# A change to a kernel

A Trainium2 kernel in raw Bass. Each change is traced through the code before it is run; then its result is given, and at the end why.

## The inputs

From the reference program:

~~~python
kernel_name = 'mk_flamingo_gated_d4_seqx_r4_ddd3a8'
~~~

The reference program's inputs, by name, type and shape:

~~~text
x: float32 [4, 512, 256]
ctx_512: float32 [4, 64, 128]
g_xattn: float32 [4]
g_ffn: float32 [4]
L0_xattn_Wk: float32 [256, 256]
L0_xattn_bk: float32 [256]
L0_xattn_Wq: float32 [256, 256]
L0_xattn_bq: float32 [256]
L0_xattn_Wv: float32 [256, 256]
L0_xattn_bv: float32 [256]
L0_xattn_Wck: float32 [128, 256]
L0_xattn_bck: float32 [256]
L0_xattn_Wcq: float32 [256, 256]
L0_xattn_bcq: float32 [256]
L0_xattn_Wcv: float32 [128, 256]
L0_xattn_bcv: float32 [256]
L0_xattn_Wp: float32 [256, 256]
L0_xattn_bp: float32 [256]
L0_ffn_W_fc: float32 [1024, 256]
L0_ffn_b_fc: float32 [1024]
L0_ffn_A_fc: float32 [16, 256]
L0_ffn_B_fc: float32 [1024, 16]
L0_ffn_W_proj: float32 [256, 1024]
L0_ffn_b_proj: float32 [256]
L0_ffn_A_proj: float32 [16, 1024]
L0_ffn_B_proj: float32 [256, 16]
L1_xattn_Wq: float32 [256, 256]
L1_xattn_Wkv: float32 [512, 128]
L1_xattn_Wo: float32 [256, 256]
L1_ffn_W_in: float32 [256, 1024]
L1_ffn_b_in: float32 [1024]
L1_ffn_W_out: float32 [1024, 256]
L1_ffn_b_out: float32 [256]
L2_xattn_Wq: float32 [256, 256]
L2_xattn_bq: float32 [256]
L2_xattn_Wk: float32 [128, 256]
L2_xattn_bk: float32 [256]
L2_xattn_Wv: float32 [128, 256]
L2_xattn_bv: float32 [256]
L2_ffn_w_g: float32 [256, 8]
L2_ffn_c_fc: float32 [8, 256, 1024]
L2_ffn_c_proj: float32 [8, 1024, 256]
L3_xattn_ln1_g: float32 [256]
L3_xattn_ln1_b: float32 [256]
L3_xattn_ln2_g: float32 [256]
L3_xattn_ln2_b: float32 [256]
L3_xattn_a1_wq: float32 [16, 256, 32]
L3_xattn_a1_wk: float32 [16, 256, 32]
L3_xattn_a1_wv: float32 [16, 256, 32]
L3_xattn_a1_li1_w: float32 [512, 256]
L3_xattn_a1_li1_b: float32 [256]
L3_xattn_a1_lnx_g: float32 [256]
L3_xattn_a1_lnx_b: float32 [256]
L3_xattn_a1_lny_g: float32 [256]
L3_xattn_a1_lny_b: float32 [256]
L3_xattn_a1_ln3_g: float32 [256]
L3_xattn_a1_ln3_b: float32 [256]
L3_xattn_a1_li2_w: float32 [256, 1024]
L3_xattn_a1_li2_b: float32 [1024]
L3_xattn_a1_li3_w: float32 [1024, 256]
L3_xattn_a1_li3_b: float32 [256]
L3_xattn_a2_wq: float32 [16, 256, 32]
L3_xattn_a2_wk: float32 [16, 128, 32]
L3_xattn_a2_wv: float32 [16, 128, 32]
L3_xattn_a2_li1_w: float32 [512, 256]
L3_xattn_a2_li1_b: float32 [256]
L3_xattn_a2_lnx_g: float32 [256]
L3_xattn_a2_lnx_b: float32 [256]
L3_xattn_a2_lny_g: float32 [128]
L3_xattn_a2_lny_b: float32 [128]
L3_xattn_a2_ln3_g: float32 [256]
L3_xattn_a2_ln3_b: float32 [256]
L3_xattn_a2_li2_w: float32 [256, 1024]
L3_xattn_a2_li2_b: float32 [1024]
L3_xattn_a2_li3_w: float32 [1024, 256]
L3_xattn_a2_li3_b: float32 [256]
L3_ffn_gate_w: float32 [16, 256]
L3_ffn_gate_bias: float32 [16]
L3_ffn_gate_proj: float32 [16, 352, 256]
L3_ffn_up_proj: float32 [16, 352, 256]
L3_ffn_down_proj: float32 [16, 256, 352]
L3_ffn_shared_gate_w: float32 [704, 256]
L3_ffn_shared_up_w: float32 [704, 256]
L3_ffn_shared_down_w: float32 [256, 704]
~~~

## The kernel

This version passes the check below. Parts that the changes do not touch are left out, as marked.

~~~python
import concourse.bass as bass
from concourse import mybir
from contextlib import ExitStack
F32 = mybir.dt.float32
U32 = mybir.dt.uint32
BF16 = mybir.dt.bfloat16
ALU = mybir.AluOpType
ACT = mybir.ActivationFunctionType
AX, AXY = mybir.AxisListType.X, mybir.AxisListType.XY
RMAX = bass.bass_isa.ReduceOp.max
P = 128
B, T, C = 4, 512, 256
QT = T // P
NT = B * QT
KC = C // P
TC, CC = 64, 128
H = 16
FF = 4 * C
FC = FF // P
# ... lines 20 to 24 left out
E2, CAP = 8, 640
# ... lines 26 to 28 left out
EPS = 1e-5
ROUND = 12582912.0
NEG = -1e30
PACKS = {
    "w0a": dict(wq=2 * 512, wk=2 * 512, wv=2 * 256, wcq=2 * 256, wck=256, wcv=256, wp=2 * 256,
                bq=4, bk=4, bcq=2, bck=2),
# ... lines 35 to 44 left out
ROWS = ["b0v", "b0cv", "b0p", "b0proj", "b1out", "b2v", "ln1g", "ln1b", "ln2g", "ln2b",
        "a1li1b", "a1li3b", "a2li1b", "a2li3b"]
NROWS = len(ROWS) * C + E3
# ... lines 48 to 55 left out
def width(pack):
    return sum(PACKS[pack].values())
def program(nc, x_in, ctxT_in, ctx_in, gates_in, packs_in, lora_in, rows_in, e2_in, e3_in,
            slots2, yslots2, slots3, yslots3, out):
    ctx = ExitStack()
    with ctx:
        def sems(stage, names):
            return dict(**{n: ctx.enter_context(nc.semaphore(f"{stage}_{n}")) for n in names.split()})
        LAY, at = {}, 0
# ... lines 65 to 71 stand in the diff
                   ("more", 1024)]
        for name, n in regions:
            LAY[name] = (at, n)
            at += n
        arena = ctx.enter_context(nc.sbuf_tensor("arena", [P, at], F32))
# ... lines 77 to 87 left out
        def region(name, off=0, n=None):
            a, size = LAY[name]
            n = size - off if n is None else n
            assert off + n <= at - a
            return arena[:, a + off:a + off + n]
        def view(name, pattern, start=0, cols=None, **k):
            return region(name, start, cols).rearrange(pattern, **k)
        PS = ctx.enter_context(nc.psum_tensor("PS", [P, 8, 512], F32))
        X = view("X", "p (t c) -> p t c", c=C)
        XN = view("V", "p (t c) -> p t c", 0, NT * C, c=C)
        XNT = view("V", "p (k n) -> p k n", 0, KC * NT * P, k=KC)
        ident = region("ident")
        ones = region("ones")
        small = region("small")
        tg = region("tgate")
        xn = view("xn", "p (t c) -> p t c", c=C)
        xT = view("xT", "p (k n) -> p k n", k=KC)
        xT2 = view("Pr", "p (k n) -> p k n", 2 * T, KC * T, k=KC)
        qT = view("qT", "p (k n) -> p k n", n=T)
        kT = view("kT", "p (k n) -> p k n", n=T)
        hT = arena[:, LAY["qT"][0]:LAY["qT"][0] + FC * T].rearrange("p (k n) -> p k n", n=T)
        PRB = [region("yT", i * 512, 512) for i in range(6)]
        BYLEN = {4: region("y", 0, 4 * 512), 3: region("PT", 0, 4 * 384), 2: region("more", 0, 4 * 256),
                 1: region("PT", 4 * 384, 4 * 128)}
        L3ROWS = 6 * C
        turned2 = region("rows", L3ROWS, 4 * 256)
        xn_of = [xn, view("rows", "p (t c) -> p t c", L3ROWS + 4 * C, QT * C, c=C)]
        row = {n: region("rows", i * C, C) for i, n in enumerate(ROWS)}
        gbias = region("rows", len(ROWS) * C, E3)
        def pack_views(names, start, name):
            off = start
            res = {}
            for pk in names:
                d = {}
                for k, n in PACKS[pk].items():
                    d[k] = region(name, off, n)
                    off += n
                res[pk] = dict(**d)
# ... lines 126 to 132 stand in the diff
        win = region("Pr", 0, 2 * FF)
        def kv_views(name, off, d):
            nch, heads = H * d // P, P // (2 * d)
            w = T + H * d
            both = region(name, off, B * w).rearrange("p (b w) -> p b w", b=B)
            kb = both[:, :, 0:T].rearrange("p b (c h n) -> p c b h n", c=nch, h=heads)
            vb = both[:, :, T:w].rearrange("p b (r e) -> p b r e", r=H // 2)
            return dict(k=kb, v=vb, d=d, nch=nch, heads=heads), off + B * w
# ... lines 141 to 143 left out
        def narrow(bank):
            half_ = B * TC
            return (lambda c: PS[:, bank, c * half_:(c + 1) * half_],
                    lambda b: PS[:, bank + 1 + b // 2, b % 2 * H * D0:(b % 2 + 1) * H * D0])
        for kv in (kv0, kv1):
# ... lines 149 to 158 left out
        ctxdup = region("ctx", 0, B * 2 * TC).rearrange("p (b j n) -> p b j n", b=B, j=2)
        ctxT = region("ctx", B * 2 * TC, B * TC)
        so = [0]
        def scratch(n):
            so[0] += n
            assert so[0] <= LAY["small"][1], so[0]
            return small[:, so[0] - n:so[0]]
        stats = scratch(QT * 6)
        mv = scratch(QT * 2)
        rstd = scratch(QT)
        varp = scratch(QT)
        nmax = scratch(64)
        rsum = scratch(64)
        rrec = scratch(64)
        amax = scratch(16)
        mhalf = scratch(4)
        em = scratch(2)
        parity = scratch(2)
        group16 = scratch(4)
        group32 = scratch(2)
        nothing = scratch(1)
        bqm = scratch(8)
        bk0 = scratch(2)
        carrier = scratch(1)
        cround = scratch(1)
        wcomb = scratch(NT * NX3)
# ... lines 185 to 190 stand in the diff
        xf = sems("features", "xn_ready xT_psum xT_act xT_dve")
        N_L01, N_D, N_E, N_F, N_CTX, N_G, N_H = 0, 12, 16, 20, 24, 25, 49
        J_D, J_E, J_F, J_G, J_H = 12, 16, 20, 24, 40
        class Chain:
            def __init__(self, eng, sem, base=0, it=None, per=0):
                self.eng, self.sem, self.base, self.it, self.per, self.n = eng, sem, base, it, per, 0
            def value(self, n):
                return self.base + (n if self.it is None else self.it * self.per + n)
            def mark(self, ins):
                ins.then_inc(self.sem, 1)
                self.n += 1
                return self.n
            def wait(self, n):
                self.eng.wait_ge(self.sem, self.value(n))
            def link(self, ins):
                self.wait(self.mark(ins))
            def close(self):
                assert self.it is None or self.n == self.per, f"{self.sem}: {self.n} steps, {self.per} said"
            def after(self, iterations=1):
                return self.base + self.n * iterations
        def dve_stats(src, tiles):
            nc.vector.memset(carrier, 0.0)
            for t in tiles:
                last = nc.vector.bn_stats(stats[:, 6 * t:6 * t + 6], src(t))
            return last
        def dve_norm(ch, it, src, dst, n=QT, first=0):
            v = nc.vector
            ch.link(dve_stats(src, range(first, n)))
            v.memset(carrier, 0.0)
            for t in range(n):
                last = v.bn_aggr(mv[:, 2 * t:2 * t + 2], stats[:, 6 * t:6 * t + 6])
            ch.link(last)
            v.tensor_scalar(varp[:, 0:n], mv3[:, 0:n, 1], EPS, None, ALU.add).then_inc(norm["var"], 1)
            v.wait_ge(norm["rstd"], it + 1)
            for t in range(n):
                last = v.tensor_scalar(dst(t), src(t), mv[:, 2 * t:2 * t + 1], rstd[:, t:t + 1],
                                       ALU.subtract, ALU.mult)
            return last
        def pool_norm(pool, it, n=QT):
            pool.wait_ge(norm["var"], it + 1)
            nc.gpsimd.tensor_tensor(rstd[:, 0:n], varp[:, 0:n], mhalf[:, 0:n], ALU.pow).then_inc(norm["rstd"], 1)
        def dve_moments(ch, j, src):
            ch.link(dve_stats(src, range(QT)))
            if j:
                nc.vector.wait_ge(xf["xn_ready"], j)
# ... lines 236 to 239 left out
            nc.vector.tensor_scalar(varp, mv3[:, :, 1], EPS, None, ALU.add).then_inc(norm["var"], 1)
        def pool_normed(pool, j, src, dst):
            pool_norm(pool, j)
            pool.wait_ge(norm["rstd"], j + 1)
# ... lines 244 to 247 left out
        def pe_to_features(src, nchunk, bank0):
            last = []
            for c in range(nchunk):
                for t in range(QT):
                    ins = nc.tensor.transpose(PS[:, bank0 + c, t * P:(t + 1) * P],
                                              src[:, t, c * P:(c + 1) * P], ident)
                last.append(ins)
            return last
        def pe_turn_x(pe, j, src, bank=6):
# ... lines 257 to 259 left out
        def pe_x_here(pe, j):
            pe.wait_ge(xf["xT_act"], j + 1)
            pe.wait_ge(xf["xT_dve"], j + 1)
        def pe_features(pe, j):
            pe_turn_x(pe, j, xn)
            pe_x_here(pe, j)
# ... lines 266 to 272 left out
        def act_context_values(act, s, kv):
            for b in range(B):
                act.wait_ge(s["kv_psum"], kv["v_here"](b))
                src = kv["v_at"](b).rearrange("p (r j e) -> p r j e", j=2, e=kv["d"])
                vb = kv["v"][:, b].rearrange("p r (j e) -> p r j e", j=2)
# ... lines 278 to 280 left out
        def dve_context(v, s, kv, bk, bv, tmp, ch, values=True):
            for c in range(kv["nch"]):
                v.wait_ge(s["kv_psum"], kv["k_here"](c))
                src = kv["k_at"](c).rearrange("p (b n) -> p b n", b=B)
# ... lines 285 to 291 left out
            for b in range(B if values else 0):
                v.wait_ge(s["kv_psum"], kv["v_here"](b))
                src = kv["v_at"](b)
                if bv is not None:
                    t = tmp[:, b * H * kv["d"]:(b + 1) * H * kv["d"]]
                    ch.link(nc.vector.tensor_tensor(t, src, bv, ALU.add))
                    src = t
                vb = kv["v"][:, b].rearrange("p r (j e) -> p r j e", j=2)
# ... lines 300 to 315 left out
        def turned(kt, causal):
            lo, hi = span(kt, causal)
            n = (hi - lo) // P
            home = turned2 if n == 2 and causal else BYLEN[n]
            return home.rearrange("p (h q) -> p h q", h=4)
# ... lines 321 to 324 left out
        def head_of(cfg, g, hh):
            c, turn = chunk_of(cfg, g)
            strip = (0, 2, 1, 3)[hh]
            rows = slice(64 * (strip // 2), 64 * (strip // 2) + 64)
# ... lines 329 to 394 left out
                        ins = nc.tensor.matmul(PS[:, cfg["bank"]["v"] + i % 2, 0:nv], cfg["xkv"][:, k, c * P:(c + 1) * P],
                                               cfg["wv"][:, k * nv:(k + 1) * nv], start=k == 0, stop=k == KC - 1)
# ... lines 397 to 399 left out
                        ins = nc.tensor.matmul(PS[:, cfg["bank"][what] + i % 2, :], w, src[:, k, :], start=k == 0, stop=k == KC - 1)
# ... lines 401 to 442 left out
            def scores(n, hhs):
                g, t = steps[n]
                w = widths(t, cfg["causal"])[1]
                for hh in hhs:
                    if n >= 1:
                        pe.wait_ge(s["probs"], tally(cfg, it, "probs", (n - 1) * 4 + hh + 1))
                    q, k, _ = head_of(cfg, g, hh)
                    ins = nc.tensor.matmul(PS[:, hh, 0:w], q[:, t * P:(t + 1) * P], k[:, 0:w],
                                           start=True, stop=not cfg["causal"])
                    if not cfg["causal"]:
                        ins.then_inc(s["scores"], 1)
                if cfg["causal"]:
                    for hh in hhs:
                        nc.tensor.matmul(PS[:, hh, t * P:w], ident16[:, :], causal16[:, :], start=False, stop=True
                                         ).then_inc(s["scores"], 1)
# ... lines 458 to 535 left out
        def dve_self(v, s, it, cfg, ch, between=None):
# ... lines 537 to 585 left out
                        nc.vector.tensor_copy(cfg["shares"].rearrange("p (n e) -> p n e", e=cfg["d"]),
                                              share.unsqueeze(2).to_broadcast([P, T // cfg["d"], cfg["d"]])
                                              ).then_inc(s["rrec"], 1)
# ... lines 589 to 610 left out
                    ins = nc.tensor.matmul(PS[:, cfg["bank"] + c, :], cfg["wq"][:, k * H * d + c * P:k * H * d + (c + 1) * P],
                                           xT[:, k, :], start=k == 0, stop=k == KC - 1)
# ... lines 613 to 731 left out
            nc.vector.tensor_reduce(rsum[:, folded:], region("Pr", last, 1024).rearrange("p (h n) -> p h n", n=TC),
                                    AX, ALU.add)
# ... lines 734 to 767 left out
        def dve_join(v, s, it, b, gate, ch, biased=None):
# ... lines 769 to 777 left out
        def dve_residual(v, s, it, b, bank0, gate, bias, ch, src=None):
# ... lines 779 to 832 left out
        def plain_copy_act():
            nc.scalar.activation(xT[:, 0, :], PS[:, 6, :], ACT.Copy).then_inc(xf["xT_act"], 1)
        def plain_copy_dve():
            nc.vector.tensor_copy(xT[:, 1, :], PS[:, 7, :]).then_inc(xf["xT_dve"], 1)
        def XT(j):
            return j * KC + KC
# ... lines 839 to 858 left out
            nc.tensor.matmul(PS[:, 3, 0:8], region("shift"), b0qk, start=True, stop=True).then_inc(cst["shifted"], 1)
# ... lines 860 to 862 left out
            nc.vector.tensor_scalar(bqm[:, 0:4:2], w0["bq"][:, 0:4:2], D0 ** -0.5, None, ALU.mult)
            nc.vector.tensor_scalar(bqm[:, 1:4:2], bqm[:, 4:6], D0 ** -0.5, None, ALU.mult)
            nc.vector.tensor_tensor(bk0, w0["bk"][:, 0:4:2], bqm[:, 6:8], ALU.add).then_inc(cst["masks"], 1)
# ... lines 866 to 877 left out
        odd3 = arena[:, LAY["kv"][0] + o3:LAY["kv"][0] + o3 + 4 * T].rearrange("p (c n) -> p c n", c=4)
# ... lines 879 to 884 left out
        def v0_on_dve(t, bank):
            of = PS[:, bank, 0:C].rearrange("p (h x e) -> p h x e", x=2, e=D0)
            bias = row["b0v"].rearrange("p (h x e) -> p h x e", x=2, e=D0)
# ... lines 888 to 919 left out
        dve_step = sems("dve", "step")["step"]
        done = sems("done", "stages")["stages"]
        STAGE = {n: i + 1 for i, n in enumerate("l01 l1ffn l2a route2 l2moe l3a route3".split())}
        sd = sems("l1ffn", "win_psum win_act win_dve amax amax_all scale xq_act xq h_psum h hq_act hq out_psum "
                           "used")
# ... lines 925 to 999 left out
        def dve_scale(v, i, ch):
# ... lines 1001 to 1005 left out
            nc.vector.reciprocal(ax[:, c + 3:c + 4], ax[:, c + 2:c + 3]).then_inc(sd["scale"], 1)
        def dve_l1ffn(v, base):
            s = sd
            v.memset(scratch(1), 0.0).then_inc(s["h"], 4)
# ... lines 1010 to 1012 left out
            with v.Fori(0, B) as b:
                ch = Chain(v, dve_step, base, b, 3)
                dve_norm(ch, N_D + b, lambda t: X[:, bass.ds(b * QT + t, 1), :].rearrange("p a c -> p (a c)"),
                         lambda t: xn[:, t, :]).then_inc(xf["xn_ready"], 1)
                v.wait_ge(xf["xn_ready"], b + (J_D + 1))
                ch.link(nc.vector.tensor_reduce(ax[:, bass.ds(b, 1)], xn, AXY, ALU.max, apply_absolute_value=True))
                v.wait_ge(xf["xT_psum"], XT(b + J_D))
                nc.vector.tensor_copy(XNT[:, 1, rows_of(b)], PS[:, 7, :]).then_inc(xf["xT_dve"], 1)
# ... lines 1021 to 1041 left out
            ch = Chain(v, dve_step, ch.after(B))
            dve_scale(v, 1, ch)
            for b in range(B + 1):
                for f in range(FC + 1) if b < B else ():
                    if f < FC:
                        v.wait_ge(s["hq_act"], b * FC + f + 1)
                        mark = ch.mark(nc.vector.tensor_scalar(hT[:, f, :], hT[:, f, :], ROUND, 32767.0,
                                                               ALU.subtract, ALU.min))
                    if f > 0:
                        ch.wait(mark if f == FC else mark - 1)
                        nc.vector.tensor_scalar(hT[:, f - 1, :], hT[:, f - 1, :], -32768.0, ax[:, 14:15],
                                                ALU.max, ALU.mult).then_inc(s["hq"], 1)
                if b > 0:
                    m = b - 1
                    for i in range(2):
                        v.wait_ge(s["out_psum"], m * 2 + i + 1)
                        prod = PS[:, OUT1[m % 2] + 2 * i:OUT1[m % 2] + 2 * i + 2, 0:C]
# ... lines 1059 to 1163 stand in the diff
        sr = sems("route", "lg lg_psum")
        s2m = sems("l2moe", "masks rank_psum diff ediff slots scattered x0 x1 xT_psum xT copied y0_stored y1_stored "
                   "first wa wb act_in hidden o_psum")
        s3m = sems("l3moe", "sig index chosen rank_psum slots scattered x0 x1 x2 w0 w1 w2 xT_psum xT copied "
                   "y0_stored y1_stored y2_stored gathered0 gathered1 gathered2 gathered3" + MOE_SEMS)
# ... lines 1169 to 1178 stand in the diff
        def pe_logits(pe, cfg):
            e = cfg["e"]
            def product(b):
                pe.wait_ge(xf["xT_act"], cfg["j0"] + b + 1)
                pe.wait_ge(xf["xT_dve"], cfg["j0"] + b + 1)
                if b >= 2:
                    pe.wait_ge(sr["lg"], cfg["r0"] + b - 1)
                for t in range(QT):
                    for k in range(KC):
                        ins = nc.tensor.matmul(PS[:, 4 + b % 2, t * e:(t + 1) * e], cfg["xts"][b][:, k, t * P:(t + 1) * P],
                                               cfg["w"][:, k * e:(k + 1) * e], start=k == 0, stop=k == KC - 1)
                ins.then_inc(sr["lg_psum"], 1)
            for b in range(B):
                pe.wait_ge(xf["xn_ready"], cfg["j0"] + b + 1)
                for ins in pe_to_features(cfg["keep"][:, b * QT:(b + 1) * QT, :], KC, (6, 2)[b % 2]):
                    ins.then_inc(xf["xT_psum"], 1)
                if b > 0:
                    product(b - 1)
            product(B - 1)
        def act_logits(act, cfg):
            for b in range(B):
                act.wait_ge(xf["xT_psum"], XT(cfg["j0"] + b))
                if b >= 2:
                    act.wait_ge(sr["lg_psum"], cfg["r0"] + b - 1)
                nc.scalar.activation(cfg["xts"][b][:, 0, :], PS[:, (6, 2)[b % 2], :], ACT.Copy).then_inc(xf["xT_act"], 1)
        def dve_logits(v, base, cfg):
            ch = Chain(v, dve_step, base)
            e = cfg["e"]
            for b in range(B + 1):
                if b < B:
                    dve_norm(ch, cfg["n0"] + b, lambda t: X[:, b * QT + t, :], lambda t: cfg["keep"][:, b * QT + t, :]
                             ).then_inc(xf["xn_ready"], 1)
                if b > 0:
                    m = b - 1
                    v.wait_ge(xf["xT_psum"], XT(cfg["j0"] + m))
                    if m >= 2:
                        v.wait_ge(sr["lg_psum"], cfg["r0"] + m - 1)
                    nc.vector.tensor_copy(cfg["xts"][m][:, 1, :], PS[:, (7, 3)[m % 2], :]).then_inc(xf["xT_dve"], 1)
                    if m >= 1:
                        copy_logits(v, cfg, m - 1)
            copy_logits(v, cfg, B - 1)
            v.wait_ge(sr["lg"], cfg["r0"] + B)
            return ch.after()
        def copy_logits(v, cfg, b):
            n = QT * cfg["e"]
            v.wait_ge(sr["lg_psum"], cfg["r0"] + b + 1)
            nc.vector.tensor_copy(cfg["lg"][:, b * n:(b + 1) * n], PS[:, 4 + b % 2, 0:n]).then_inc(sr["lg"], 1)
        def pool_logits(pool, cfg):
            for b in range(B):
                pool_norm(pool, cfg["n0"] + b)
        def dve_rank(ch, val, rank, e, n=NT):
# ... lines 1230 to 1246 left out
        lg2 = region("PT", 0, NT * E2)
        lg3 = region("PT", 0, NT * E3)
        chosen3 = temps[:, 4096 - NT * E3:]
        def dve_route2(v, base):
# ... lines 1251 to 1293 left out
            spare = temp(nseg)
# ... lines 1295 to 1316 left out
        def dve_route3(v, base):
# ... lines 1318 to 1350 left out
            wk = wcomb[:, 0:TOPK3 * NT].rearrange("p (k t) -> p k t", k=TOPK3)
# ... lines 1352 to 1716 left out
                nc.vector.tensor_copy(xsT3[i].rearrange("p k n -> p (k n)"), PS[:, 6, :]).then_inc(s["xT"], 1)
# ... lines 1718 to 1947 left out
            def scaled(name, stage, b, src, dst):
                n = N3(name, b)
                pool_norm(pool, n)
                pool.wait_ge(norm["rstd"], n + 1)
                for t in range(QT):
                    ins = g.tensor_scalar(dst[:, t, :], src(t), mv[:, 2 * t:2 * t + 1], rstd[:, t:t + 1],
                                          ALU.subtract, ALU.mult)
                ins.then_inc(xf["xn_ready"], 1)
# ... lines 1956 to 1997 left out
        def dve_l3a(v, base):
            ch = Chain(v, dve_step, base)
            V = nc.vector
            def affine(b, stage, src, g):
                dve_moments(ch, J3(stage, b), src)
                to = x1s[b % 2]
# ... lines 2004 to 2007 left out
            def affine_end(name, b, bb):
                to = x1s[b % 2]
# ... lines 2010 to 2014 left out
            def first(b):
                affine(b, 0, lambda t: X[:, b * QT + t, :], row["ln1g"])
# ... lines 2017 to 2019 left out
            def second(b):
                affine(b, 2, tiles_of(x1s[b % 2]), row["ln2g"])
# ... lines 2022 to 2033 left out
            def joined(stage, b):
                s, it = (sf, B + X3(stage // 2, b)) if stage % 2 else (so_, 2 * B + X3(stage // 2, b))
                to = x1s[b % 2] if stage % 2 else xns[b % 2]
# ... lines 2037 to 2057 left out
            def shift(b, t):
                dve_cross_shift(v, sc_, b + 2 * B, t, ch)
# ... lines 2060 to 2135 left out
            v.memset(scratch(1), 0.0).then_inc(done, 1)
# ... lines 2137 to 2145 left out
        def _(sp):
            sp.dma_start(X, x_in.rearrange("(t p) c -> p t c", p=P)).then_inc(ld["x"], 16)
            n = width("w0a")
            sp.dma_start(region("wa", 0, n), packs_in["w0a"]).then_inc(ld["w0a"], 16)
            sp.dma_start(region("ctx"), ctxT_in).then_inc(ld["ctx"], 16)
            every = rows_in.rearrange("a n -> (a n)")
            sp.dma_start(region("rows", 0, L3ROWS), every[0:L3ROWS].partition_broadcast(P)).then_inc(ld["small"], 16)
            sp.dma_start(region("gates"), gates_in.rearrange("a n -> (a n)").partition_broadcast(P)).then_inc(ld["small"], 16)
            sp.dma_start(lora, lora_in).then_inc(ld["small"], 16)
            sp.dma_start(region("wa", n + width("w0f"), width("w1a")), packs_in["w1a"]).then_inc(ld["w1a"], 16)
            sp.dma_start(region("wa", n, width("w0f")), packs_in["w0f"]).then_inc(ld["w0f"], 16)
            sp.dma_start(region("wf", 0, width("w1f")), packs_in["w1f"]).then_inc(ld["w1f"], 16)
            sp.wait_ge(cst["ready"], 1)
            sp.dma_start(slots2[0:S2, :].rearrange("(t p) c -> p t c", p=P),
                         zeros[:, :].unsqueeze(1).to_broadcast([P, S2 // P, C])).then_inc(ld["zeroed"], 16)
            sp.dma_start(yslots2[S2:S2 + P, :], zeros[:, :]).then_inc(ld["zeroed"], 16)
# ... lines 2162 to 2170 stand in the diff
                off += width(name)
# ... lines 2172 to 2177 stand in the diff
            sp_moe3(sp)
            for q in range(B):
                sp.wait_ge(s3m["acc"], 4 + 2 * NT + (q + 1) * TOPK3)
                sp.dma_start(out[q * T:(q + 1) * T, :].rearrange("(t p) c -> p t c", p=P), X[:, q * QT:(q + 1) * QT, :]
# ... lines 2182 to 2184 left out
        def _(pool):
            g = nc.gpsimd
            n = [0]
            def link(ins):
                n[0] += 1
                ins.then_inc(cst["step"], 1)
                pool.wait_ge(cst["step"], n[0])
# ... lines 2192 to 2220 left out
            def quantise_w1():
                pool.wait_ge(sq["w1scale"], 1)
                for i, w in enumerate((w1f["winT"], w1f["wout"])):
                    for f in range(0, FC, 2):
                        wf = w[:, f * C:(f + 2) * C].rearrange("p (f c) -> p f c", f=2)
                        inv, sc = (aw[:, o + 8 * i + f:o + 8 * i + f + 2].unsqueeze(2).to_broadcast([P, 2, C])
# ... lines 2227 to 2235 left out
            def scaled(stage, b):
                pool_normed(pool, J01(stage, b), lambda t: X[:, b * QT + t, :], xn_of[b % 2])
            def biased(stage, b):
                if stage < 2:
                    pool.wait_ge(xf["xn_ready"], J01(stage, b) + 1)
                    xr = X[:, b * QT:(b + 1) * QT, :]
                    nc.gpsimd.tensor_tensor(xr, xr, row[("b0p", "b0proj")[stage]].unsqueeze(1).to_broadcast([P, QT, C]),
                                            ALU.add).then_inc(norm["biased"], 1)
            def folded(stage, b, tiles):
                pool_cross(pool, sc_, X01(stage, b), tiles, folds)
            for a in range(0, B, 2):
                if a == 0:
# ... lines 2248 to 2250 left out
                    for to, of in ((wq0, w0["wq"]), (wk0, w0["wk"])):
                        to = to.rearrange("p (k h x e) -> p k h x e", k=4, h=4, x=2)
                        of = of.rearrange("p (k x h s) -> p k x h s", k=4, x=2, h=4)
# ... lines 2254 to 2273 left out
                normed(2, a + 1)
                folded(1, a, range(2, QT))
                folded(1, a + 1, range(2))
                if a + 2 < B:
# ... lines 2278 to 2286 stand in the diff
            pool_logits(pool, logits3())
            pool_moe3(pool)
        @block.tensor
        def _(pe):
# ... lines 2291 to 2298 left out
            pe_context(pe, s0k, kv0, w0["wck"], w0["wcv"], ctxT, lambda b: ctxdup[:, b].rearrange("p j n -> p (j n)"), w0_here)
# ... lines 2300 to 2302 left out
            pe_x_here(pe, J01(0, 0))
# ... lines 2304 to 2314 left out
            for a in range(0, B, 2):
# ... lines 2316 to 2360 left out
                pe_x_here(pe, J01(2, a + 1))
# ... lines 2362 to 2366 left out
                pe_cross_turns(pe, sc_, X01(1, a + 1), c1c, a + 1)
                if a + 2 < B:
                    turn_x(0, a + 2)
                pe_cross_values(pe, sc_, X01(1, a + 1), c1c, a + 1)
# ... lines 2371 to 2377 stand in the diff
            nc.tensor.matmul(PS[:, 1, 0:2 * NT * E2], ones, masks, start=True, stop=True
                             ).then_inc(s2m["rank_psum"], 1)
            pe.wait_ge(done, STAGE["route2"])
            pe_context3(pe)
# ... lines 2382 to 2385 left out
            pe_logits(pe, logits3())
# ... lines 2387 to 2390 left out
            pe.wait_ge(done, STAGE["route3"])
# ... lines 2392 to 2395 left out
        def _(act):
            act.wait_ge(ld["small"], 48)
            nc.scalar.activation(tg, region("gates"), ACT.Tanh).then_inc(gate_ready, 1)
            def turned_x(stage, b):
                act.wait_ge(xf["xT_psum"], XT(J01(stage, b)))
# ... lines 2401 to 2405 left out
            for a in range(0, B, 2):
# ... lines 2407 to 2421 left out
                for b in (a, a + 1):
                    act_cross_q(act, sc_, X01(1, b), c1c)
                    act_cross_probs(act, sc_, X01(1, b))
                    if b == a:
                        turned_x(2, a + 1)
                    elif a + 2 < B:
                        turned_x(0, a + 2)
# ... lines 2429 to 2435 stand in the diff
            act_moe2(act)
            act.wait_ge(ld["w3a"], 16)
            act.wait_ge(ld["w3b"], 16)
            act_l3a(act)
            act_logits(act, logits3())
# ... lines 2441 to 2446 left out
        def _(v):
            ch = Chain(v, dve_step)
            def moments(stage, b):
                dve_moments(ch, J01(stage, b), lambda t: X[:, b * QT + t, :])
            def turned_x(stage, b):
                v.wait_ge(xf["xT_psum"], XT(J01(stage, b)))
# ... lines 2453 to 2463 left out
            v.wait_ge(ld["small"], 48)
# ... lines 2465 to 2470 left out
            def widest(i):
# ... lines 2472 to 2476 left out
                if i:
                    v.memset(carrier, 0.0).then_inc(sq["amax"], 1)
            def widest_w1(i):
# ... lines 2480 to 2484 left out
                if i:
                    ch.link(nc.vector.tensor_scalar(aw[:, 16:32], aw[:, 0:16], 1e-8, 1.0 / 127.0, ALU.max, ALU.mult))
                    nc.vector.reciprocal(aw[:, 32:48], aw[:, 16:32]).then_inc(sq["w1scale"], 1)
            def quantise_w0(step):
# ... lines 2489 to 2493 left out
                w, inv, sc = (w0f["wfc"], w0f["wproj"])[i], amax[:, 8 + i:9 + i], amax[:, 4 + i:5 + i]
                first, second = ((inv, ROUND), (ROUND, 127.0), (-128.0, sc))[op]
# ... lines 2496 to 2502 left out
            def shift(stage, b, t):
                dve_cross_shift(v, sc_, X01(stage, b), t, ch)
            for a in range(0, B, 2):
# ... lines 2506 to 2555 left out
                shift(1, a + 1, 0)
                joined(2, a)
                shift(1, a + 1, 1)
                if a + 2 < B:
                    moments(0, a + 2)
                shift(1, a + 1, 2)
                shift(1, a + 1, 3)
                dve_cross_shares(v, sc_, X01(1, a + 1), c1c, ch, folds)
                if a + 2 < B:
                    turned_x(0, a + 2)
                dve_cross_y(v, sc_, X01(1, a + 1), c1c, ch)
            joined(2, B - 1)
            v.memset(scratch(1), 0.0).then_inc(done, 1)
# ... lines 2569 to 2575 stand in the diff
            base = dve_l3a(v, base)
            base = dve_logits(v, base, logits3())
            base = dve_route3(v, base)
            dve_shared3(v, 0)
            dve_moe3(v)
            dve_shared3(v, 1)
            dve_combine3(v)
def kernel(**inputs):
# ... lines 2584 to 2596 left out
    def heads(w):
        return w.transpose(1, 0, 2).reshape(w.shape[1], -1)
# ... lines 2599 to 2622 left out
    rows = [x0["bv"], x0["bcv"], x0["bp"], f0["b_proj"], f1["b_out"], x2["bv"], x3["ln1_g"], x3["ln1_b"],
            x3["ln2_g"], x3["ln2_b"], x3["a1_li1_b"], x3["a1_li3_b"], x3["a2_li1_b"], x3["a2_li3_b"], f3["gate_bias"]]
    ctx = a["ctx_512"]
    ctxT = ctx.transpose(2, 0, 1)
# ... lines 2627 to 2648 left out
    scratch = [nc.dram_tensor(name, (n, C), F32, kind="Internal").ap()
# ... lines 2650 to 2656 left out
~~~

## The check

Each version is built for the chip and then run in the instruction-level simulator with its race detector on. The run must end, and the outputs must be finite and agree with the reference within bounds. A version can fail by a data race, a semaphore race, a deadlock, NaN or inf, wrong values, a read of memory that it has not written, or a refusal by the build. The simulator fills memory that was never written with NaN and refuses most reads of bytes that still belong to an earlier tile.

## Change 1, to the kernel above

~~~diff
--- before.py
+++ after.py
@@ -65,7 +65,7 @@
         regions = [("X", NT * C), ("rows", NROWS),
                    ("ident", P), ("ones", P), ("causal", P), ("later", P), ("upto", P), ("shift", P), ("ctx", 3 * B * TC),
                    ("in16", 8), ("in64", 2), ("lower", E3 * E3), ("gates", 8),
-                   ("tgate", 8), ("small", 860),
+                   ("tgate", 8), ("small", 924),
                    ("qT", 4 * T), ("kT", 4 * T), ("V", QT * 512), ("y", QT * 512), ("spare", 1024),
                    ("xn", QT * C), ("xT", KC * T), ("yT", KC * T), ("Pr", 2 * 1024), ("PT", 2 * 1024),
                    ("kv", 10368), ("wa", width("w0a") + width("w0f") + width("w1a")), ("wf", 2 * 2048 + FC),
@@ -126,7 +126,8 @@
             return res
         W = pack_views(["w0a", "w0f", "w1a"], 0, "wa")
         W.update(pack_views(["w1f"], 0, "wf"))
-        W.update(pack_views(["w2a"], 0, "kv"))
+        W.update(pack_views(["w2a"], L3ROWS, "rows"))
+        assert L3ROWS + width("w2a") <= LAY["rows"][1]
         W3_OFF = width("w2a") + 64
         W.update(pack_views(["w3a", "w3b", "w3g"], W3_OFF, "kv"))
         KV3_OFF = W3_OFF + width("w3a") + width("w3b") + width("w3g")
@@ -185,6 +186,7 @@
         aw = scratch(3 * 16)
         ax = scratch(16)
         mv3 = mv.rearrange("p (t k) -> p t k", k=2)
+        mv_of, varp_of, rstd_of = ([scratch(QT * k) for _ in range(B)] for k in (2, 1, 1))
         ld = sems("ld", "zeroed x ctx small w0a w0f w1a w1f w2a w3a w3b w3g stored ctx3 rows")
         cst = sems("const", "step ready masks shifted packed")
         norm = sems("norm", "var rstd biased")
@@ -1059,105 +1061,266 @@
                         xt = X[:, m * QT + 2 * i:m * QT + 2 * i + 2, :]
                         ch.link(nc.vector.scalar_tensor_tensor(out=xt, in0=prod, scalar=tg[:, 5:6], in1=xt,
                                                                op0=ALU.mult, op1=ALU.add))
-            v.memset(scratch(1), 0.0).then_inc(done, 1)
+                    if m == B - 1:
+                        v.memset(scratch(1), 0.0).then_inc(done, 1)
+                    dve_moments2(ch, m)
             return ch.after()
-        s2 = sems("l2a", "kv_psum kv q_psum q vb scores shifted probs pT_psum pT heads")
+        s2 = sems("l2a", "kv_psum kv q_psum q added scores shifted probs pT_psum pT heads")
         w2 = W["w2a"]
         k2T = region("spare", 0, KC * B * TC).rearrange("p (c n) -> p c n", c=KC)
-        v2b = region("spare", KC * B * TC, C + 1)
-        v2 = region("Pr", 512, B * (C + 1)).rearrange("p (b e) -> p b e", b=B)
-        p2, pT2 = region("Pr", 0, QT * TC), region("PT", 0, QT * TC)
+        v2 = region("Pr", 512, B * C).rearrange("p (b e) -> p b e", b=B)
+        p2 = [region("Pr", i * QT * TC, QT * TC) for i in range(2)]
+        pT2 = [region("PT", 512 + i * QT * TC, QT * TC) for i in range(2)]
+        q2 = [odd3[:, KC * i:KC * (i + 1), :] for i in range(2)]
+        xn2 = [view(n, "p (t c) -> p t c", 0, QT * C, c=C) for n in ("xn", "more", "xT", "yT")]
+        xT_other = view("yT", "p (k n) -> p k n", k=KC)
+        xts2 = [xT, xT_other]
+        def xT_first(b):
+            return hT[:, KC * b:KC * (b + 1), :]
+        def x_rows(b):
+            return lambda t: X[:, b * QT + t, :]
+        def dve_moments2(ch, b):
+            ch.link(dve_stats(x_rows(b), range(QT)))
+            nc.vector.memset(carrier, 0.0)
+            for t in range(QT):
+                last = nc.vector.bn_aggr(mv_of[b][:, 2 * t:2 * t + 2], stats[:, 6 * t:6 * t + 6])
+            ch.link(last)
+            nc.vector.tensor_scalar(varp_of[b], mv_of[b].rearrange("p (t k) -> p t k", k=2)[:, :, 1], EPS, None, ALU.add
+                                    ).then_inc(norm["var"], 1)
+        def pool_power2(pool, n, b):
+            pool.wait_ge(norm["var"], n + b + 1)
+            nc.gpsimd.tensor_tensor(rstd_of[b], varp_of[b], mhalf, ALU.pow).then_inc(norm["rstd"], 1)
+        def pool_l2a(pool):
+            for b in range(B):
+                if b == 2:
+                    pool.wait_ge(done, STAGE["l1ffn"])
+                pool_power2(pool, N_E, b)
+                pool.wait_ge(norm["rstd"], N_E + b + 1)
+                for t in range(QT):
+                    ins = nc.gpsimd.tensor_scalar(xn2[b][:, t, :], X[:, b * QT + t, :], mv_of[b][:, 2 * t:2 * t + 1],
+                                                  rstd_of[b][:, t:t + 1], ALU.subtract, ALU.mult)
+                ins.then_inc(xf["xn_ready"], 1)
+            for b in range(B):
+                pool_power2(pool, N_F, b)
         def pe_l2a(pe):
             s = s2
-            pe.wait_ge(ld["w2a"], 16)
-            pe.wait_ge(done, STAGE["l1ffn"])
-            for c in range(KC):
-                nc.tensor.matmul(PS[:, c, 0:B * TC], w2["wk"][:, c * P:(c + 1) * P], ctxT, start=True, stop=True
-                                 ).then_inc(s["kv_psum"], 1)
-            for b in range(B):
-                nc.tensor.matmul(PS[:, 4 + b, 0:C], ctxdup[:, b].rearrange("p j n -> p (j n)"), w2["wv"],
-                                 start=True, stop=True).then_inc(s["kv_psum"], 1)
-            pe.wait_ge(s["kv"], KC + B)
-            with pe.Fori(0, B) as b:
-                pe_features(pe, b + J_E)
+            def turned(j, src):
+                pe.wait_ge(xf["xn_ready"], j + 1)
+                for ins in pe_to_features(src, KC, 6):
+                    ins.then_inc(xf["xT_psum"], 1)
+            def first(b):
+                turned(J_E + b, xn2[b])
+            def query(b):
+                pe_x_here(pe, J_E + b)
                 for c in range(KC):
                     for k in range(KC):
-                        ins = nc.tensor.matmul(PS[:, 6 + c, :], w2["wq"][:, k * C + c * P:k * C + (c + 1) * P],
-                                               xT[:, k, :], start=k == 0, stop=k == KC - 1)
+                        ins = nc.tensor.matmul(PS[:, 4 + c, :], w2["wq"][:, k * C + c * P:k * C + (c + 1) * P],
+                                               xT_first(b)[:, k, :], start=k == 0, stop=k == KC - 1)
                     ins.then_inc(s["q_psum"], 1)
+            def context():
+                pe.wait_ge(done, STAGE["l1ffn"])
+                for c in range(KC):
+                    nc.tensor.matmul(PS[:, 0, c * B * TC:(c + 1) * B * TC], w2["wk"][:, c * P:(c + 1) * P], ctxT,
+                                     start=True, stop=True).then_inc(s["kv_psum"], 1)
+                for b in range(B):
+                    nc.tensor.matmul(PS[:, 1 + b // 2, b % 2 * C:(b % 2 + 1) * C], ctxdup[:, b].rearrange("p j n -> p (j n)"),
+                                     w2["wv"], start=True, stop=True).then_inc(s["kv_psum"], 1)
+            def scores(b):
+                if b < 2:
+                    pe.wait_ge(s["kv"], KC + B)
+                else:
+                    pe.wait_ge(s["pT"], b - 1)
                 pe.wait_ge(s["q"], b * KC + KC)
                 for t in range(QT):
                     for c in range(KC):
-                        ins = nc.tensor.matmul(PS[:, 0, t * TC:(t + 1) * TC], qT[:, c, t * P:(t + 1) * P],
-                                               k2T[:, c, bass.ds(b * TC, TC)], start=c == 0, stop=c == KC - 1)
+                        ins = nc.tensor.matmul(PS[:, b % 2, t * TC:(t + 1) * TC], q2[b % 2][:, c, t * P:(t + 1) * P],
+                                               k2T[:, c, b * TC:(b + 1) * TC], start=c == 0, stop=c == KC - 1)
                 ins.then_inc(s["scores"], 1)
+            def probs(b):
                 pe.wait_ge(s["probs"], b + 1)
                 for i in range(2):
-                    ins = nc.tensor.transpose(PS[:, 1, i * P:(i + 1) * P], p2[:, i * P:(i + 1) * P], ident)
+                    ins = nc.tensor.transpose(PS[:, b % 2, (2 + i) * P:(3 + i) * P], p2[b % 2][:, i * P:(i + 1) * P], ident)
                 ins.then_inc(s["pT_psum"], 1)
+            def heads(b):
                 pe.wait_ge(s["pT"], b + 1)
-                pe.wait_ge(s["vb"], b + 1)
+                if b:
+                    pe.wait_ge(s["added"], b)
                 for t in range(QT):
                     half_rows = slice(TC * (t % 2), TC * (t % 2) + TC)
-                    ins = nc.tensor.matmul(PS[:, 2 + t, 0:C + 1], pT2[half_rows, (t // 2) * P:(t // 2 + 1) * P],
-                                           v2b[half_rows, :], start=True, stop=True)
+                    ins = nc.tensor.matmul(PS[:, 2 + t % 2, t // 2 * C:(t // 2 + 1) * C],
+                                           pT2[b % 2][half_rows, (t // 2) * P:(t // 2 + 1) * P], v2[half_rows, b, :],
+                                           start=True, stop=True)
                 ins.then_inc(s["heads"], 1)
+            def second(b):
+                if b:
+                    pe_x_here(pe, J_F + b - 1)
+                turned(J_F + b, XN[:, b * QT:(b + 1) * QT, :])
+            def product(b):
+                pe_x_here(pe, J_F + b)
+                if b >= 2:
+                    pe.wait_ge(sr["lg"], b - 1)
+                for t in range(QT):
+                    for k in range(KC):
+                        ins = nc.tensor.matmul(PS[:, 4 + b % 2, t * E2:(t + 1) * E2], xts2[b % 2][:, k, t * P:(t + 1) * P],
+                                               w2["wg"][:, k * E2:(k + 1) * E2], start=k == 0, stop=k == KC - 1)
+                ins.then_inc(sr["lg_psum"], 1)
+            pe.wait_ge(ld["w2a"], 16)
+            pe.wait_ge(norm["var"], N_E + 3)
+            first(0)
+            query(0)
+            first(1)
+            context()
+            scores(0)
+            query(1)
+            first(2)
+            probs(0)
+            scores(1)
+            query(2)
+            first(3)
+            heads(0)
+            probs(1)
+            scores(2)
+            query(3)
+            heads(1)
+            probs(2)
+            scores(3)
+            second(0)
+            heads(2)
+            probs(3)
+            second(1)
+            product(0)
+            heads(3)
+            second(2)
+            product(1)
+            second(3)
+            product(2)
+            product(3)
         def act_l2a(act):
             s = s2
-            with act.Fori(0, B) as b:
-                act.wait_ge(xf["xT_psum"], XT(b + J_E))
-                plain_copy_act()
+            def turned(j, to):
+                act.wait_ge(xf["xT_psum"], XT(j))
+                nc.scalar.activation(to, PS[:, 6, :], ACT.Copy).then_inc(xf["xT_act"], 1)
+            def first(b):
+                turned(J_E + b, xT_first(b)[:, 0, :])
+            def query(b):
+                for c in range(KC):
+                    act.wait_ge(s["q_psum"], b * KC + c + 1)
+                    nc.scalar.activation(q2[b % 2][:, c, :], PS[:, 4 + c, :], ACT.Identity, bias=w2["bq"][:, c:c + 1]
+                                         ).then_inc(s["q"], 1)
+            def probs(b):
                 act.wait_ge(s["shifted"], b + 1)
-                nc.scalar.activation(p2, p2, ACT.Exp).then_inc(s["probs"], 1)
+                nc.scalar.activation(p2[b % 2], p2[b % 2], ACT.Exp).then_inc(s["probs"], 1)
+            def turned_probs(b):
                 act.wait_ge(s["pT_psum"], b + 1)
-                nc.scalar.activation(pT2, PS[:, 1, 0:2 * P], ACT.Copy).then_inc(s["pT"], 1)
+                nc.scalar.activation(pT2[b % 2], PS[:, b % 2, 2 * P:4 * P], ACT.Copy).then_inc(s["pT"], 1)
+            def second(b):
+                if b >= 2:
+                    act.wait_ge(sr["lg_psum"], b - 1)
+                turned(J_F + b, xts2[b % 2][:, 0, :])
+            first(0)
+            query(0)
+            first(1)
+            probs(0)
+            query(1)
+            first(2)
+            turned_probs(0)
+            probs(1)
+            query(2)
+            first(3)
+            turned_probs(1)
+            probs(2)
+            query(3)
+            turned_probs(2)
+            probs(3)
+            second(0)
+            turned_probs(3)
+            second(1)
+            second(2)
+            second(3)
         def dve_l2a(v, base):
             s = s2
-            for c in range(KC):
-                v.wait_ge(s["kv_psum"], c + 1)
-                nc.vector.tensor_scalar(k2T[:, c, :], PS[:, c, 0:B * TC], w2["bk"][:, c:c + 1], None, ALU.add
-                                        ).then_inc(s["kv"], 1)
-            for b in range(B):
-                v.wait_ge(s["kv_psum"], KC + b + 1)
-                nc.vector.tensor_tensor(v2[:, b, 0:C], PS[:, 4 + b, 0:C], row["b2v"], ALU.add)
-                v.memset(v2[:, b, C:C + 1], 1.0).then_inc(s["kv"], 1)
-            v.wait_ge(s["kv"], KC + B)
-            def first_norm(b, ch):
-                dve_norm(ch, N_E + b, lambda t: X[:, bass.ds(b * QT + t, 1), :].rearrange("p a c -> p (a c)"),
-                         lambda t: xn[:, t, :]).then_inc(xf["xn_ready"], 1)
-            def batch_row(b, ch, last=False):
-                nc.vector.tensor_copy(v2b, v2[:, bass.ds(b, 1), :].rearrange("p b e -> p (b e)")).then_inc(s["vb"], 1)
-                v.wait_ge(xf["xT_psum"], XT(b + J_E))
-                plain_copy_dve()
+            ch = Chain(v, dve_step, base)
+            def turned(j, to):
+                v.wait_ge(xf["xT_psum"], XT(j))
+                nc.vector.tensor_copy(to, PS[:, 7, :]).then_inc(xf["xT_dve"], 1)
+            def first(b):
+                turned(J_E + b, xT_first(b)[:, 1, :])
+            def context():
+                v.wait_ge(s["kv_psum"], KC)
                 for c in range(KC):
-                    v.wait_ge(s["q_psum"], b * KC + c + 1)
-                    nc.vector.tensor_scalar(qT[:, c, :], PS[:, 6 + c, :], w2["bq"][:, c:c + 1], None, ALU.add
-                                            ).then_inc(s["q"], 1)
+                    nc.vector.tensor_scalar(k2T[:, c, :], PS[:, 0, c * B * TC:(c + 1) * B * TC], w2["bk"][:, c:c + 1], None,
+                                            ALU.add).then_inc(s["kv"], 1)
+                for b in range(B):
+                    v.wait_ge(s["kv_psum"], KC + b // 2 * 2 + 2)
+                    nc.vector.tensor_tensor(v2[:, b, :], PS[:, 1 + b // 2, b % 2 * C:(b % 2 + 1) * C], row["b2v"], ALU.add
+                                            ).then_inc(s["kv"], 1)
+            def four(of, b):
+                return of[:, b * QT:(b + 1) * QT]
+            def shift(b):
                 v.wait_ge(s["scores"], b + 1)
-                sc = PS[:, 0, 0:QT * TC].rearrange("p (t n) -> p t n", t=QT)
-                ch.link(nc.vector.tensor_reduce(nmax[:, 0:QT], sc, AX, ALU.max))
-                nc.vector.tensor_tensor(p2.rearrange("p (t n) -> p t n", t=QT), sc,
-                                        nmax[:, 0:QT].unsqueeze(2).to_broadcast([P, QT, TC]), ALU.subtract
+                if b >= 2:
+                    v.wait_ge(s["pT_psum"], b - 1)
+                sc = PS[:, b % 2, 0:QT * TC].rearrange("p (t n) -> p t n", t=QT)
+                ch.link(nc.vector.tensor_reduce(four(nmax, b), sc, AX, ALU.max))
+                nc.vector.tensor_tensor(p2[b % 2].rearrange("p (t n) -> p t n", t=QT), sc,
+                                        four(nmax, b).unsqueeze(2).to_broadcast([P, QT, TC]), ALU.subtract
                                         ).then_inc(s["shifted"], 1)
-                if not last:
-                    first_norm(b + 1, ch)
+            def shares(b):
+                v.wait_ge(s["probs"], b + 1)
+                ch.link(nc.vector.tensor_reduce(four(rsum, b), p2[b % 2].rearrange("p (t n) -> p t n", t=QT), AX, ALU.add))
+                ch.link(nc.vector.reciprocal(four(rrec, b), four(rsum, b)))
+                ch.link(nc.vector.tensor_scalar(four(rrec, b), four(rrec, b), tg[:, 2:3], None, ALU.mult))
+            def added(b):
                 v.wait_ge(s["heads"], b + 1)
-                ch.link(nc.vector.reciprocal(rrec[:, 0:QT].unsqueeze(2), PS[:, 2:2 + QT, C:C + 1]))
-                ch.link(nc.vector.tensor_scalar(rsum[:, 0:QT], rrec[:, 0:QT], tg[:, 2:3], None, ALU.mult))
                 for t in range(QT):
-                    xt = X[:, bass.ds(b * QT + t, 1), :].rearrange("p a c -> p (a c)")
-                    ins = nc.vector.scalar_tensor_tensor(out=xt, in0=PS[:, 2 + t, 0:C], scalar=rsum[:, t:t + 1],
-                                                         in1=xt, op0=ALU.mult, op1=ALU.add)
-                ch.link(ins)
-            ch = Chain(v, dve_step, base)
-            first_norm(0, ch)
-            base = ch.after()
-            with v.Fori(0, B - 1) as b:
-                ch = Chain(v, dve_step, base, b, 6)
-                batch_row(b, ch)
-                ch.close()
-            ch = Chain(v, dve_step, ch.after(B - 1))
-            batch_row(B - 1, ch, last=True)
+                    ins = nc.vector.scalar_tensor_tensor(out=X[:, b * QT + t, :], in0=PS[:, 2 + t % 2, t // 2 * C:(t // 2 + 1) * C],
+                                                         scalar=rrec[:, b * QT + t:b * QT + t + 1], in1=X[:, b * QT + t, :],
+                                                         op0=ALU.mult, op1=ALU.add)
+                ins.then_inc(s["added"], 1)
+                v.wait_ge(s["added"], b + 1)
+                dve_moments2(ch, b)
+            def scaled(b):
+                v.wait_ge(norm["rstd"], N_F + b + 1)
+                for t in range(QT):
+                    ins = nc.vector.tensor_scalar(XN[:, b * QT + t, :], X[:, b * QT + t, :], mv_of[b][:, 2 * t:2 * t + 1],
+                                                  rstd_of[b][:, t:t + 1], ALU.subtract, ALU.mult)
+                ins.then_inc(xf["xn_ready"], 1)
+            def second(b):
+                if b >= 2:
+                    v.wait_ge(sr["lg_psum"], b - 1)
+                turned(J_F + b, xts2[b % 2][:, 1, :])
+            def logits(b):
+                copy_logits(v, dict(e=E2, lg=lg2, r0=0), b)
+            first(0)
+            first(1)
+            context()
+            shift(0)
+            first(2)
+            shares(0)
+            shift(1)
+            first(3)
+            shares(1)
+            added(0)
+            shift(2)
+            scaled(0)
+            shares(2)
+            added(1)
+            shift(3)
+            second(0)
+            scaled(1)
+            shares(3)
+            added(2)
+            second(1)
+            logits(0)
+            scaled(2)
+            added(3)
+            second(2)
+            logits(1)
+            scaled(3)
+            second(3)
+            logits(2)
+            logits(3)
+            v.wait_ge(sr["lg"], B)
             v.memset(scratch(1), 0.0).then_inc(done, 1)
             return ch.after()
         MOE_SEMS = " wa wb act_in dve_in hidden o_psum acc used extra"
@@ -1169,10 +1332,6 @@
         gtile = hT.rearrange("p a n -> p (a n)")
         etile = region("Pr", 0, 4096)
         temps = region("spare", 0, 4096)
-        xT_other = view("yT", "p (k n) -> p k n", k=KC)
-        def logits2():
-            return dict(keep=XN, xts=[(xT, xT_other)[b % 2] for b in range(B)], w=w2["wg"], e=E2, lg=lg2,
-                        j0=J_F, n0=N_F, r0=0)
         def logits3():
             return dict(keep=XN3, xts=[XNT[:, :, b * T:(b + 1) * T] for b in range(B)], w=W["w3g"]["gw"], e=E3,
                         lg=lg3, j0=J_H, n0=N_H, r0=B)
@@ -2162,9 +2321,8 @@
             sp.dma_start(slots3.rearrange("(t p) c -> p t c", p=P),
                          zeros[:, :].unsqueeze(1).to_broadcast([P, NB3 * ST3, C])).then_inc(ld["zeroed"], 16)
             sp.wait_ge(done, STAGE["l01"])
-            sp.dma_start(region("rows", L3ROWS), every[L3ROWS:NROWS].partition_broadcast(P)).then_inc(ld["rows"], 16)
+            sp.dma_start(region("rows", L3ROWS, width("w2a")), packs_in["w2a"]).then_inc(ld["w2a"], 16)
             sp.wait_ge(done, STAGE["l1ffn"])
-            sp.dma_start(region("kv", 0, width("w2a")), packs_in["w2a"]).then_inc(ld["w2a"], 16)
             off = W3_OFF
             for name in ("w3a", "w3b", "w3g"):
                 sp.dma_start(region("kv", off, width(name)), packs_in[name]).then_inc(ld[name], 16)
@@ -2172,6 +2330,7 @@
             sp.wait_ge(done, STAGE["l2a"])
             sp.dma_start(ctok, ctx_in.rearrange("p (b c) -> p b c", b=B)).then_inc(ld["ctx3"], 16)
             sp.wait_ge(done, STAGE["route2"])
+            sp.dma_start(region("rows", L3ROWS), every[L3ROWS:NROWS].partition_broadcast(P)).then_inc(ld["rows"], 16)
             sp_moe2(sp)
             sp.wait_ge(done, STAGE["route3"])
             sp_shared3(sp)
@@ -2278,9 +2437,7 @@
                     normed(0, a + 2)
                 folded(1, a + 1, range(2, QT))
             pool_l1ffn(pool)
-            with pool.Fori(0, B) as b:
-                pool_norm(pool, N_E + b)
-            pool_logits(pool, logits2())
+            pool_l2a(pool)
             pool_scatter2(pool)
             pool_moe2(pool)
             pool_l3a(pool)
@@ -2371,7 +2528,6 @@
             out(1, B - 1, c1o)
             pe_l1ffn(pe)
             pe_l2a(pe)
-            pe_logits(pe, logits2())
             pe.wait_ge(s2m["masks"], 1)
             masks = temps[:, 2 * NT * E2:4 * NT * E2]
             nc.tensor.matmul(PS[:, 0, 0:2 * NT * E2], region("upto"), masks, start=True, stop=True)
@@ -2429,7 +2585,6 @@
                     act_cross_shares(act, sc_, X01(1, b), c1c)
             act_l1ffn(act)
             act_l2a(act)
-            act_logits(act, logits2())
             act.wait_ge(s2m["diff"], 1)
             diff = temps[:, 6 * NT * E2 + 2 * NT:6 * NT * E2 + 3 * NT]
             nc.scalar.activation(diff, diff, ACT.Exp).then_inc(s2m["ediff"], 1)
@@ -2569,7 +2724,6 @@
             base = ch.after()
             base = dve_l1ffn(v, base)
             base = dve_l2a(v, base)
-            base = dve_logits(v, base, logits2())
             base = dve_route2(v, base)
             base = dve_context3(v, base)
             dve_moe2(v)
~~~

### Trace

1. Hunks, in order.
 - `small` 860 to 924.
 - Pack `w2a` moves from `kv` to `rows` at L3ROWS.
 - New `mv_of`, `varp_of`, `rstd_of`.
 - l1ffn tail: `done` is incremented inside the m loop, then `dve_moments2`.
 - l2a is unrolled: `p2`, `pT2`, `q2`, `xn2`, `xts2`, banks 0-7, semaphore `added` replaces `vb`, Pool makes xn2, and the route-2 logits are folded in.
 - `logits2` and its callers are removed.
 - SP loads `w2a` after l01 and `rows` after route2.

2. Scratch. Per batch 8+4+4 = 16 columns, four batches 64, which equals 924-860. The m==B-1 guard keeps the `done` memset in l1ffn to one `scratch(1)`. The arena grows 256 bytes; widths of `w0f` and `w1a` are left out, so its total cannot be formed.

3. `w2a` home. From the removed slices and the new ones: wq 512, wk 256, wv 256, wg 16, bq 2, bk 2 = 1044 columns. `rows` beyond 1536 has 2048+E3, so the assert holds. `b2v` is row 5, below L3ROWS, and is loaded at the start. The l01 users there (`turned2`, `xn_of[1]`) were already fenced by `sp.wait_ge(done, STAGE["l01"])`. The later `rows` load waits route2; the DVE reaches it after `logits(3)`, hence after the PE's last read of `wg`. Any wait on `ld["rows"]` is in left-out lines; the rows it brings are layer 3's norms, biases and gate bias, needed after route2.

4. l1ffn tail. X is linked for i = 0 and 1 before `dve_moments2` reads it. Stats and aggregates are linked, then `var` rises. Extra chain marks come after the f loop; inside it `mark - 1` is still the previous f. `var` goes 17, 18, 19, 20 for m = 0..3, matching N_E = 16.

5. Pool. b=0 waits var 17 and writes `xn`; b=1 waits 18 and writes `more`; b=2 waits `done` and writes `xT`, b=3 `yT`, 1024 columns each. Pow is followed by a wait on `rstd` before its use. Does a later DVE write of `mv_of[b]` race with Pool's read? `added(0)` waits heads 1; on the PE `first(3)` with `xn_ready` 20 precedes `heads(0)`, so all four Pool batches are complete. The same chain means the DVE's `xn_ready` increment to 21 cannot be taken for a Pool one. The left-out l1ffn lines could use `more`; nothing printed does.

6. Early PE start. `pe.wait_ge(norm["var"], N_E + 3)` lets `first(0)` write banks 6 and 7 while the DVE may still read m=3 in `OUT1[1]` to +3. OUT1 is left out. The wait for m=2, together with `context()` waiting for `done` before touching banks 0-2, fits OUT1 with the odd batch low; the printed lines do not contradict it. `query(0)` in banks 4, 5 waits the DVE's `first(0)`, which follows all of l1ffn. The hT writes of `first(0)` follow `xT_psum`, and matmuls complete in order on the PE, so the m=3 reads of hT are over.

7. Banks 6/7 later. `first(1)` follows `pe_x_here` in `query(0)`, `first(2)` follows `query(1)`, `first(3)` follows `query(2)`, `second(0)` follows `query(3)`, and `second(b)` waits for J_F+b-1. Banks 4/5: `query(1)` follows `scores(0)`, which waits q 2; `query(3)` follows `scores(2)`, q 6; `product(0)` follows `scores(3)`, q 8; `product(2)` waits lg 1.

8. Banks 0-3. Context writes keys to bank 0 (512 columns, both chunks) and values to banks 1 and 2. The DVE waits kv_psum 2, then 4 for b=0,1 and 6 for b=2,3, so each bank is fully written before it is read. `scores(0)` waits kv 6. Probs transposes go to columns 256-511 of the score bank after `probs`, hence after the shift's reads. `scores(2)` waits pT 1, `scores(3)` pT 2. In `heads`, t=0,2 use rows 0-63 and bank 2, t=1,3 rows 64-127 and bank 3. The Trainium skill's PSUM page forbids different row tiles of one bank at once; here each row tile has its own bank. `heads(b)` waits added b.

9. Buffers.
 - q2[0]: the Activation engine rewrites it after q_psum of `query(2)`, behind `scores(0)` on the PE.
 - p2[0]: `shift(2)` waits pT_psum 1, and `shares(0)` precedes it on the DVE.
 - pT2[0]: `turned_probs(2)` waits pT_psum 3, behind `heads(0)`.
 - Pr: p2 0-511, v2 512-1535. PT: lg2 0-127, pT2 512-1023. Disjoint.
 - xT: `second(0)` comes after `first(2)` on the PE; `second(2)` waits lg_psum 1. yT alike with `first(3)`.
 - XN covers V and y, 4096 columns; XNT there was last used in l1ffn.
 - q2 lies in `odd3`, offset `o3`, left out; whether the w3 loads reach it is unseen. The name puts it with the layer-3 views, after those packs.

10. Values. Token block t of p2 lands in half t%2 of transposed block t//2, which `heads` reads with v2's duplicated rows. `added` reads bank 2+t%2, column t//2*C, and scales by `rrec` at b*QT+t: the reciprocal sum of the exponentials times the gate, each step linked. This replaces the former ones column. The bias moved to `ACT.Identity` with a [P,1] bias, legal. X is waited through `added` before the moments and `scaled` read it.

11. Deadlock, by hand.
 - First: PE f0, q0, f1, context, scores 0; DVE f0, f1, context, shift 0; the Activation engine f0, q0, f1, probs 0, q1, f2.
 - Then PE probs 0, scores 1 (q 4), q2, f3, heads 0; DVE f2, shares 0, shift 1, f3, shares 1, added 0.
 - Middle: scores 2, q3, heads 1 (added 1), probs 2, scores 3. `scaled(0)` gets rstd 21 from Pool, whose var 21 came from `added(0)`. `second(0)` follows on PE, Activation and DVE.
 - End: heads 3 needs added 3, before the DVE's `second(1)`. DVE `logits(0)` needs product 0, before PE heads 3. `scaled(3)` follows `logits(1)`; product 1 precedes PE `second(3)`. `product(3)` needs lg 2, copied before. All proceed.

12. Semaphore counts. xT_psum gains 2 per batch for eight batches, xT_act and xT_dve one each, xn_ready 4+4, var and rstd 4+4, sr lg 4: stage 3's bases (24, r0 = B) agree with the removed code's. Names used before definition (`lg2`, `sr`) are read only when the blocks run.

13. Weighing. No fault is found in printed lines. The riskiest access is the early transpose into banks 6 and 7, resting on `norm["var"], N_E + 3` and the unseen OUT1; next come `o3` and `more`. The forecast is a pass.

Verdict before the run: it passes the check (chance of passing: 79 in 100).

### Result

The version passed the check. It also gave the right result on a Trainium2 chip.

## Why change 1 passed

A near version failed with a data race:

~~~text
PsumBankConflict: PSUM bank conflict (core 0): PE WRITE(PS) and the earlier PE WRITE(PS) both use PSUM bank 2, partitions 0-31, and nothing orders them: the earlier instruction is PE instruction #2734 and engine PE is only synchronized with PE instructions through #2713. PSUM collision: two Tensor Engine matmuls from different row tiles (stationary operands at SBUF partitions 0 and 64, tiling mode 64x128) write the same PSUM bank quadrant (partitions 0-127 and 0-127) without ordering. The PE array runs different row tiles of one tiling mode concurrently; on trn2 this is NRT error 1004 (PSUM_COLLISION) at 4 or more fp32 columns per matmul and silently wrong sums at 1-2 columns.
[cut]
~~~

From that version to this one:

~~~diff
--- before.py
+++ after.py
@@ -1148,5 +1148,5 @@
                 for t in range(QT):
                     half_rows = slice(TC * (t % 2), TC * (t % 2) + TC)
-                    ins = nc.tensor.matmul(PS[:, 2 + t // 2, t % 2 * C:(t % 2 + 1) * C],
+                    ins = nc.tensor.matmul(PS[:, 2 + t % 2, t // 2 * C:(t // 2 + 1) * C],
                                            pT2[b % 2][half_rows, (t // 2) * P:(t // 2 + 1) * P], v2[half_rows, b, :],
                                            start=True, stop=True)
@@ -1274,5 +1274,5 @@
                 v.wait_ge(s["heads"], b + 1)
                 for t in range(QT):
-                    ins = nc.vector.scalar_tensor_tensor(out=X[:, b * QT + t, :], in0=PS[:, 2 + t // 2, t % 2 * C:(t % 2 + 1) * C],
+                    ins = nc.vector.scalar_tensor_tensor(out=X[:, b * QT + t, :], in0=PS[:, 2 + t % 2, t // 2 * C:(t // 2 + 1) * C],
                                                          scalar=rrec[:, b * QT + t:b * QT + t + 1], in1=X[:, b * QT + t, :],
                                                          op0=ALU.mult, op1=ALU.add)
~~~

The easiest place to break is `heads(b)`. Its four matmuls alternate row tiles through `half_rows = slice(TC * (t % 2), TC * (t % 2) + TC)`: partitions 0-63 for t = 0, 2 and 64-127 for t = 1, 3. No wait separates them, and the change packs four outputs into banks 2 and 3. The old code gave each t its own bank with `PS[:, 2 + t, 0:C + 1]`.

The rule, from the message and the Trainium skill's PSUM page: TensorE writes from different row tiles of one tiling mode may not share a bank and quadrant at once. In-order issue on PE does not lift this.

This version writes `PS[:, 2 + t % 2, t // 2 * C:(t // 2 + 1) * C]`, so bank 2 receives only rows 0-63 and bank 3 only rows 64-127. The next batch reuses both after `pe.wait_ge(s["added"], b)`, and `added` reads the same slices.

The near version wrote `2 + t // 2`, so t = 0 and t = 1 both hit bank 2. That fits the message: bank 2, operands at partitions 0 and 64, mode 64x128, PE #2734 synchronised only through #2713. The pair is likely t = 0 and t = 1 of one batch; the batch is not named. That version on a chip: not run.

The trace in hindsight. The forecast was right. Step 8 decided it: "here each row tile has its own bank", recounted as bank 2 for t = 0, 2 and bank 3 for t = 1, 3. The weighing left this place out of its riskiest accesses, though the near version broke there.

Step 11 is false in order: after "scores 0" it says "Then PE probs 0", but `query(1)` and `first(2)` come between; "Middle: scores 2" also skips `probs(1)`. The corrected order still proceeds.

Steps 6 and 9 rested on left-out `OUT1` and `o3`, and step 5 on left-out l1ffn lines about `more`. The pass settles these for the simulator's checks; the chip run shows a right result.

The other counts hold on recount: 64 columns, 1044 columns, `kv` 6, `var` 17 to 20, `rstd` 21.

To carry over. When a change packs several matmul outputs into fewer PSUM banks, list for each matmul the start partition of its stationary operand and its tiling mode beside its bank, and check that unordered matmuls of one tiling mode from different row tiles never share a bank and quadrant.
